# A change to a kernel

A Trainium2 kernel in raw Bass. Each change is traced through the code before it is run; then its result is given, and at the end why.

## The inputs

From the reference program:

~~~python
kernel_name = 'mk_recurrent_d1_jaxref_r8_073b31'
_drawn_inputs = setup_inputs
def setup_inputs(seed: int=0):
    np.random.seed(seed)
    _w = jnp.asarray
    def _L0_attn_setup():
        import jax, jax.numpy as jnp
        import numpy as np
        D_MODEL = 256
        NHEAD = 16
        LN_EPS = 1e-05
        key = jax.random.key(seed)
        ks = jax.random.split(key, 6)
        scale = 1.0 / np.sqrt(D_MODEL)
        return {'x': jax.random.normal(ks[0], (4, 512, D_MODEL), dtype=jnp.float32), 'Wq': jax.random.normal(ks[1], (D_MODEL, D_MODEL), dtype=jnp.float32) * scale, 'Wv': jax.random.normal(ks[2], (D_MODEL, D_MODEL), dtype=jnp.float32) * scale, 'Wg': jax.random.normal(ks[3], (D_MODEL, D_MODEL), dtype=jnp.float32) * scale, 'Wo': jax.random.normal(ks[4], (D_MODEL, D_MODEL), dtype=jnp.float32) * scale, 'beta': jnp.full((NHEAD,), -0.2, dtype=jnp.float32), 'ln_g': jnp.ones((D_MODEL,), dtype=jnp.float32), 'ln_b': jnp.zeros((D_MODEL,), dtype=jnp.float32)}
    _L0_attn_in = _L0_attn_setup()
    def _L0_ffn_setup():
        import jax, jax.numpy as jnp
        import numpy as np
        NUM_EXPERTS = 8
        TOP_K = 2
        key = jax.random.key(seed)
        ks = jax.random.split(key, 5)
        B, L, D, H = (2, 256, 256, 512)
        return {'layer_input': jax.random.normal(ks[0], (B, L, D), jnp.float32), 'router_weight': jax.random.normal(ks[1], (NUM_EXPERTS, D), jnp.float32) * 0.02, 'w_in': jax.random.normal(ks[2], (NUM_EXPERTS, 2 * H, D), jnp.float32) * 0.02, 'w_out': jax.random.normal(ks[3], (NUM_EXPERTS, D, H), jnp.float32) * 0.02, 'bias': jax.random.normal(ks[4], (D,), jnp.float32) * 0.02}
    _L0_ffn_in = _L0_ffn_setup()
    _d = {'L0_attn_x': _L0_attn_in['x'], 'L0_attn_Wq': _L0_attn_in['Wq'], 'L0_attn_Wv': _L0_attn_in['Wv'], 'L0_attn_Wg': _L0_attn_in['Wg'], 'L0_attn_Wo': _L0_attn_in['Wo'], 'L0_attn_beta': _L0_attn_in['beta'], 'L0_attn_ln_g': _L0_attn_in['ln_g'], 'L0_attn_ln_b': _L0_attn_in['ln_b'], 'L0_ffn_router_weight': _L0_ffn_in['router_weight'], 'L0_ffn_w_in': _L0_ffn_in['w_in'], 'L0_ffn_w_out': _L0_ffn_in['w_out'], 'L0_ffn_bias': _L0_ffn_in['bias']}
    _x0 = _d['L0_attn_x']
    _d['L0_attn_x'] = jax.random.normal(jax.random.fold_in(jax.random.key(seed), 1), (8, 512, 256), dtype=_x0.dtype)
    del _x0
    return _d
def setup_inputs(seed=0):
    import zlib
    import numpy as np
    out = dict(_drawn_inputs(seed))
    spreads = {'L0_attn_beta': (-0.20000000298023224, 0.6),
     'L0_attn_ln_g': (1.0, 0.6),
     'L0_attn_ln_b': (0.0, 0.8)}
    factors = {'L0_attn_Wq': 6.976,
     'L0_attn_Wv': 6.883,
     'L0_attn_Wg': 7.312,
     'L0_attn_Wo': 6.877,
     'L0_ffn_router_weight': 8.0,
     'L0_ffn_w_in': 8.0,
     'L0_ffn_w_out': 8.0,
     'L0_ffn_bias': 37.82}
    for name, (base, spread) in spreads.items():
        noise = np.random.default_rng([zlib.crc32(name.encode()), seed]).standard_normal(out[name].shape)
        drawn = base * np.exp(spread * noise) if base else spread * noise
        out[name] = jnp.asarray(drawn.astype(out[name].dtype))
    for name, factor in factors.items():
        out[name] = (out[name] * factor).astype(out[name].dtype)
    return out
~~~

## The kernel

This version passes the check below. Parts that the changes do not touch are left out, as marked.

~~~python
from contextlib import ExitStack
import numpy as np
import concourse.bass as bass
from concourse import mybir
F32, F16, I32 = mybir.dt.float32, mybir.dt.float16, mybir.dt.int32
ALU, ACT, AX = mybir.AluOpType, mybir.ActivationFunctionType, mybir.AxisListType
P = 128
B, S, D = 8, 512, 256
T = B * S
NT = T // P
KD = D // P
TPC = S // P
CH = B
# ... lines 14 to 21 stand in the diff
META = 4
ROW = D + META
EW = KD * 2 * HID + KH * D
EARLY = CH - 2
PIECES = 4
# ... lines 27 to 32 stand in the diff
GROUPS = 2
GT = NT // GROUPS
GC = CH // GROUPS
WSCALE = 16.0
EPS = 1e-5
MASKED = -3.0e38
ROWS_OUT = TOPK * T
NO_ROW = float(ROWS_OUT + 1)
# ... lines 41 to 43 left out
def repeat(eng, peeled, end, stride, body):
    for i in range(0, peeled, stride):
        body(i)
    with eng.Fori(peeled, end - stride + 1, stride) as i:
        body(i)
def build(nc, x, wq, wv, wg, wo, beta, ln_g, ln_b, router, w_exp, bias, out):
    ctx = ExitStack()
    with ctx:
        def sb(name, shape, dt=F32):
            return ctx.enter_context(nc.sbuf_tensor(name, shape, dt))
        def sem(name):
            return ctx.enter_context(nc.semaphore(name))
        slots_dram = nc.dram_tensor("slots_dram", (SLOTS, ROW), F32).ap()
        y_dram = nc.dram_tensor("y_dram", (ROWS_OUT, D), F32).ap()
        w_raw = sb("w_raw", [P, E * EW])
        w_hi = w_raw[:, 0:E * EW // 2].bitcast(F16)
        w_lo = w_raw[:, E * EW // 2:E * EW].bitcast(F16)
        xst = w_raw[:, E * EW - NT * D:E * EW].rearrange("p (t d) -> p t d", d=D)
        rows_raw = sb("rows_raw", [P, NT * ROW])
# ... lines 63 to 66 left out
        WORK = 5 * KD * S + STAGES * PIECE
        work = sb("work", [P, WORK])
        at = [0]
        def part(raw, words):
            at[0] += words
            return raw[:, at[0] - words:at[0]]
        def recurrence_buffers(raw):
            n = KD * S
            return (part(raw, n).rearrange("p (m n) -> p m n", m=KD),
                    part(raw, n).rearrange("p (m n) -> p m n", m=KD),
                    part(raw, n // 2).bitcast(F16).rearrange("p (m n) -> p m n", m=KD),
                    part(raw, n // 2).bitcast(F16).rearrange("p (m n) -> p m n", m=KD))
        z = part(work, KD * S).rearrange("p (j d) -> p j d", d=D)
        gate = part(work, KD * S).rearrange("p (m n) -> p m n", m=KD)
        x_early = work[:, at[0]:WORK].rearrange("p (t d) -> p t d", d=D)
        early_buffers = recurrence_buffers(work)
        wst = part(work, STAGES * PIECE).rearrange("p (s n) -> p s n", s=STAGES)
# ... lines 84 to 102 stand in the diff
                for _ in range(CH)]
        x_late = part(w_raw, (CH - X_EARLY) * TPC * D).rearrange("p (t d) -> p t d", d=D)
        late_buffers = recurrence_buffers(w_raw)
        assert at[0] <= E * EW
        res = [a[:, :, 0, :] for a in y_in]
        def x_of(c):
            return (x_early[:, c * TPC:(c + 1) * TPC, :] if c < X_EARLY else
                    x_late[:, (c - X_EARLY) * TPC:(c - X_EARLY + 1) * TPC, :])
        at[0] = (E - 3) * EW // 2
# ... lines 112 to 123 left out
        blk_s, blk_row_f, blk_e8 = [routing((BLOCKS,), "b") for _ in range(3)]
        tok_row = routing((NT,), "t")
        blk_of = routing((BLOCKS,), "b")
        top, least, pos = [[routing((NT,), "t") for c in range(TOPK)] for _ in range(3)]
        th = routing((NT,), "t")
        not_before = routing((P,), "k", dt=F16, words=P // 2)
        ones16 = routing((P,), "k", dt=F16, words=P // 2)
        n_blk_i = routing((E,), "e", dt=I32)
        n_e, n_blk, blk_end, region, base = [routing((E,), "e") for _ in range(5)]
# ... lines 133 to 139 stand in the diff
        cols = sb("cols", [P, 4, KD])
        neg_half = sb("neg_half", [P, TPC])
        spare = sb("spare", [P, 7])
# ... lines 143 to 152 stand in the diff
        AB = [bankA, bankB]
# ... lines 154 to 161 stand in the diff
        rt_loaded, wat_loaded, cols_loaded, bias_loaded = map(
            sem, ("rt_loaded", "wat_loaded", "cols_loaded", "bias_loaded"))
        wst_loaded = [sem(f"wst_loaded{i}") for i in range(STAGES)]
        consts, pool_step = sem("consts"), sem("pool_step")
        rt_hi, rt_split = sem("rt_hi"), sem("rt_split")
        lam_th, lam_ready, bias_halved = sem("lam_th"), sem("lam_ready"), sem("bias_halved")
        wat_hi_ready, wat_lo_ready = sem("wat_hi_ready"), sem("wat_lo_ready")
        bn_done, x_var, x_rstd, x_norm = map(sem, ("bn_done", "x_var", "x_rstd", "x_norm"))
        xt_ps, xt_hi_ready, xt_lo_ready = map(sem, ("xt_ps", "xt_hi_ready", "xt_lo_ready"))
        logits_done, route_step, chosen_ready, ranks_done = map(
            sem, ("logits_done", "route_step", "chosen_ready", "ranks_done"))
        tops_ready, th_ready, routed = map(sem, ("tops_ready", "th_ready", "routed"))
        blocks_ready, rows_scattered, pads_filled = map(
            sem, ("blocks_ready", "rows_scattered", "pads_filled"))
        v_ps, q_ps, g_ps, yt_ps, zt_ps, o_ps = map(
            sem, ("v_ps", "q_ps", "g_ps", "yt_ps", "zt_ps", "o_ps"))
        states_ready, prod_ready, ybn_done, y_var, y_rstd, z_ready = map(
            sem, ("states_ready", "prod_ready", "ybn_done", "y_var", "y_rstd", "z_ready"))
        w_ready, gate_ready, p_ready, p_hi_ready, p_lo_ready, s_ready = map(
# ... lines 181 to 193 stand in the diff
        stored = sem("stored")
        x_v = x.rearrange("(t p) d -> p t d", p=P)
        out_v = out.rearrange("(t p) d -> p t d", p=P)
        y_v = y_dram.rearrange("(t p c) d -> p t c d", p=P, c=TOPK)
        slots_v = slots_dram.rearrange("(n p) r -> p n r", p=P)
        w_exp_v = w_exp.rearrange("p (n w) -> p n w", w=PIECE)
        block = ctx.enter_context(nc.Block())
        @block.sync
        def _(sp):
            def load_x(g):
                for i in range(2):
                    if not isinstance(g, int) or g >= 2:
                        sp.wait_ge(x_loaded[i], g * 8)
                    sp.dma_start(xst[:, bass.ds(g * TPC + i * TPC, TPC), :],
                                 x_v[:, bass.ds(g * TPC + i * TPC, TPC), :]).then_inc(x_loaded[i], 16)
            repeat(sp, 2, CH, 2, load_x)
            def load_w(c):
                for i in range(PIECES):
                    if not isinstance(c, int) or c * PIECES + i >= STAGES:
                        sp.wait_ge(w_lo_ready, c * PIECES + (i + 1 - STAGES))
                    sp.dma_start(wst[:, i % STAGES, :], w_exp_v[:, bass.ds(c * PIECES + i, 1), :].rearrange(
                        "p a w -> p (a w)")).then_inc(wst_loaded[i % STAGES], 16)
# ... lines 216 to 252 stand in the diff
                if c < X_POOL:
                    sp.wait_ge(pool_added, c + 1)
                else:
                    sp.wait_ge(dve_added, c + 1 - X_POOL)
                sp.dma_start(out_v[:, c * TPC:(c + 1) * TPC, :], res[c]).then_inc(stored, 16)
            sp.wait_ge(stored, 16 * CH)
        @block.gpsimd
        def _(pool):
            n = [0]
            def step(ins):
                n[0] += 1
                ins.then_inc(pool_step, 1)
                pool.wait_ge(pool_step, n[0])
# ... lines 266 to 278 left out
            def rstd(i, var_ready, count, out_ready):
# ... lines 280 to 283 left out
                pool.tensor_tensor(stat[i][:, 2, :], stat[i][:, 2, :], stat[i][:, 1, :],
                                   ALU.mult).then_inc(out_ready, 1)
# ... lines 286 to 303 left out
            def scatter(first, end):
                for a in range(first, end):
                    slot, row = scatters[a]
                    if a % (TOPK * GT) == 0:
                        pool.wait_ge(routed, a // (TOPK * GT) + 1)
                    pool.indirect_dma_start(
                        out=slots_dram, out_offset=bass.IndirectOffsetOnAxis(slot, 0),
                        in_=row, in_offset=None,
                        bounds_check=SLOTS - 1, oob_is_err=False).then_inc(rows_scattered, 16)
            done = SCATTERS_FIRST
            scatter(0, done)
            for c in range(EARLY):
                if c >= 1:
                    pool.wait_ge(z_ready, c)
                rstd(0, y_var, c + 1, y_rstd)
                end = min(done + SCATTERS_EACH, N_SCATTERS)
# ... lines 320 to 366 stand in the diff
                pool.tensor_tensor(res[c], res[c], x_of(c), ALU.add).then_inc(pool_added, 1)
            def sum_y(c):
                pool.wait_ge(y_loaded[c], 16)
                pool.tensor_tensor(res[c], y_in[c][:, :, 0, :], y_in[c][:, :, 1, :], ALU.add)\
                    .then_inc(pool_sum, 1)
            for c in range(EARLY, CH):
                pool.wait_ge(z_ready, c)
                rstd(0, y_var, c + 1, y_rstd)
                if c == EARLY:
# ... lines 376 to 380 left out
        def _(act):
            act.dma_start(rt_st[:, :, :], router).then_inc(rt_loaded, 16)
# ... lines 383 to 390 left out
            act.activation(rt[:, :, 0, :], rt_st[:, :, :], ACT.Copy, scale=WSCALE).then_inc(rt_hi, 1)
            def norm_x(g):
                i = g % AHEAD
                act.wait_ge(x_rstd, g + 1)
                for j in range(g * TPC, (g + 1) * TPC):
                    last = act.activation(rows[:, j, 0:D], xst[:, j, :], ACT.Identity,
                                          bias=stat[i][:, 2, j % TPC:j % TPC + 1],
                                          scale=stat[i][:, 1, j % TPC:j % TPC + 1])
                last.then_inc(x_norm, 1)
            def high_xt(g, i):
                act.wait_ge(xt_ps, g + 1)
                act.activation(xnT[:, g, 0:KD, :], AB[i][:, :, :], ACT.Copy).then_inc(xt_hi_ready, 1)
            def route_gates(g):
                tiles = slice(g * GT, (g + 1) * GT)
                act.wait_ge(tops_ready, g + 1)
                act.activation(th[:, tiles], th[:, tiles], ACT.Tanh, scale=0.5 / WSCALE).then_inc(th_ready, 1)
            norm_x(0)
            act.wait_ge(cols_loaded, 48)
            act.activation(cols[:, 3, :], cols[:, 0, :], ACT.Tanh, scale=0.5).then_inc(lam_th, 1)
# ... lines 410 to 420 left out
            def affine(c, buffers=early_buffers):
                _, w, _, _ = buffers
                act.wait_ge(zt_ps, c)
                if not isinstance(c, int) or c >= 2:
                    act.wait_ge(p_lo_ready, KD * (c - 1))
                for m in range(KD):
                    act.activation(w[:, m, :], bankD[:, m, :], ACT.Identity, bias=cols[:, 2, m:m + 1],
                                   scale=cols[:, 1, m:m + 1]).then_inc(w_ready, 1)
            def split_p(c, buffers=early_buffers):
                _, w, p_hi, _ = buffers
                if not isinstance(c, int) or c >= 2:
                    act.wait_ge(o_ps, c - 1)
                for m in range(KD):
                    act.wait_ge(p_ready, KD * (c - 1) + m + 1)
                    act.activation(p_hi[:, m, :], w[:, m, :], ACT.Copy).then_inc(p_hi_ready, 1)
            def convert_w(c, i):
                act.wait_ge(wst_loaded[i % STAGES], c * (PIECES // STAGES * 16) + (i // STAGES * 16 + 16))
                act.activation(w_hi[:, bass.ds((c * PIECES + i) * PIECE, PIECE)], wst[:, i % STAGES, :],
                               ACT.Copy, scale=WSCALE).then_inc(w_hi_ready, 1)
            def keep_s(c):
                act.wait_ge(o_ps, c)
                act.activation(s_all[:, bass.ds(c * TPC - TPC, TPC), :].rearrange("p t d -> p (t d)"),
                               bankC[:, :, :].rearrange("p a b -> p (a b)"), ACT.Copy,
                               scale=1.0 / WSCALE).then_inc(s_ready, 1)
            def silu_moe(*chunks):
                for c in chunks:
# ... lines 447 to 450 left out
                    act.activation(res[c], res[c], ACT.Silu).then_inc(moe_silu, 1)
            def recur(c, convert=True, between=(), buffers=early_buffers, last_early=False):
# ... lines 453 to 459 left out
                act.activation(gate, bankC[:, :, :], ACT.Silu, scale=1.0 / WSCALE).then_inc(gate_ready, 1)
# ... lines 461 to 469 left out
                for j in range(TPC):
                    last = act.activation(z[:, j, :], bankD[:, j // 2, j % 2 * D:j % 2 * D + D],
                                          ACT.Identity, bias=stat[0][:, 2, j:j + 1],
                                          scale=stat[0][:, 1, j:j + 1])
                last.then_inc(z_ready, 1)
                if later:
                    keep_s(c)
            def high_slots(b, i, first):
                act.wait_ge(slot_t_ps, b + 1)
# ... lines 479 to 509 stand in the diff
            split_p(CH, late_buffers)
            silu_moe(*range(len(SUMS_POOL) + 1, CH))
        @block.vector
        def _(dve):
            n = [0]
# ... lines 515 to 532 left out
            def low_xt(g, i):
                dve.wait_ge(xt_hi_ready, g + 1)
                dve.tensor_tensor(xnT[:, g, KD:2 * KD, :], AB[i][:, :, :], xnT[:, g, 0:KD, :],
                                  ALU.subtract).then_inc(xt_lo_ready, 1)
# ... lines 537 to 539 left out
            dve.scalar_tensor_tensor(rt[:, :, 1, :], rt_st[:, :, :], WSCALE, rt[:, :, 0, :],
                                     ALU.mult, ALU.subtract).then_inc(rt_split, 1)
# ... lines 542 to 546 left out
            def choose(g):
                tiles = slice(g * GT, (g + 1) * GT)
# ... lines 549 to 563 left out
                dve.tensor_tensor(chosen[:, g, :, :].rearrange("p e t -> p t e"), oh[0][:, tiles, :],
                                  oh[1][:, tiles, :], ALU.add).then_inc(chosen_ready, 1)
# ... lines 566 to 574 left out
            def place(g):
                tiles = slice(g * GT, (g + 1) * GT)
# ... lines 577 to 589 left out
                dve.tensor_scalar(rows[:, tiles, D + 2], th[:, tiles], -0.5 / WSCALE, 0.5 / WSCALE,
                                  ALU.mult, ALU.add).then_inc(routed, 1)
                if g == 0:
                    step(dve.tensor_tensor(base[:, :], region[:, :], run[:, 0, :, GT - 1], ALU.add))
            for g in range(CH):
# ... lines 595 to 597 left out
                if g == GC:
                    choose(0)
                    dve.wait_ge(wat_hi_ready, 1)
                    dve.scalar_tensor_tensor(wat_lo[:, :, :, :], wat_st, WSCALE, wat_hi[:, :, :, :],
                                             ALU.mult, ALU.subtract).then_inc(wat_lo_ready, 1)
# ... lines 603 to 606 left out
            def count_blocks():
# ... lines 608 to 612 left out
                step(dve.tensor_tensor_scan(blk_end[:, :], seg[:, 0, 1:E + 1], n_blk[:, :], 0.0,
                                            ALU.mult, ALU.add))
            def list_blocks():
                by_block = [P, BLOCKS, E]
                step(dve.tensor_tensor(blk_le[:, :, :], blk_end[:, :].unsqueeze(1).to_broadcast(by_block),
                                       blk_of[:, :].unsqueeze(2).to_broadcast(by_block), ALU.is_le))
                dve.tensor_tensor(blk_n[:, :, :], blk_le[:, :, :],
                                  n_blk[:, :].unsqueeze(1).to_broadcast(by_block), ALU.mult)
                step(dve.tensor_reduce(blk_e8[:, :], blk_le[:, :, :], AX.X, ALU.add))
                step(dve.tensor_reduce(blk_s[:, :], blk_n[:, :, :], AX.X, ALU.add))
# ... lines 623 to 634 stand in the diff
                states, _, _, _ = buffers
                later = not isinstance(c, int) or c >= 1
                dve.wait_ge(v_ps, c + 1)
                if later:
                    dve.wait_ge(yt_ps, c)
                for m in range(KD):
                    last = dve.tensor_tensor_scan(states[:, m, :], cols[:, 3, m:m + 1].to_broadcast([P, S]),
                                                  bankA[:, m, :], 0.0, ALU.mult, ALU.add)
# ... lines 643 to 648 left out
                dve.scalar_tensor_tensor(states, bankB[:, :, :], 1.0 / WSCALE ** 2, states,
                                         ALU.mult, ALU.mult).then_inc(prod_ready, 1)
# ... lines 651 to 671 left out
                for i in range(PIECES if convert else 0):
                    dve.wait_ge(w_hi_ready, c * PIECES + (i + 1))
                    piece = bass.ds((c * PIECES + i) * PIECE, PIECE)
                    dve.scalar_tensor_tensor(w_lo[:, piece], wst[:, i % STAGES, :], WSCALE, w_hi[:, piece],
                                             ALU.mult, ALU.subtract).then_inc(w_lo_ready, 1)
            def times_gate(c, buffers):
                _, w, p_hi, p_lo = buffers
                for m in range(KD):
# ... lines 680 to 682 left out
                    dve.tensor_tensor(w[:, m, :], w[:, m, :], gate[:, m, :], ALU.mult).then_inc(p_ready, 1)
                for m in range(KD):
                    dve.wait_ge(p_hi_ready, KD * (c - 1) + m + 1)
                    dve.tensor_tensor(p_lo[:, m, :], w[:, m, :], p_hi[:, m, :], ALU.subtract)\
                       .then_inc(p_lo_ready, 1)
            repeat(dve, 2, EARLY, 1, recur)
            dve.wait_ge(rows_scattered, 16 * N_SCATTERS)
            def low_slots(b, i):
# ... lines 691 to 731 stand in the diff
                   .then_inc(moe_sum, 1)
            def finish(c):
                dve.wait_ge(moe_silu, c + 1)
                if c < CH - 1:
                    dve.wait_ge(s_ready, c + 1)
                    dve.tensor_tensor(res[c], res[c], s_all[:, c * TPC:(c + 1) * TPC, :], ALU.mult)\
# ... lines 738 to 743 left out
            def add_x(c):
                dve.wait_ge(gated, c + 1)
                dve.wait_ge(x_early_loaded, 16 * X_EARLY)
                dve.wait_ge(x_late_loaded, 16)
                dve.tensor_tensor(res[c], res[c], x_of(c), ALU.add).then_inc(dve_added, 1)
# ... lines 749 to 764 left out
        def _(pe):
            def three(out_ap, pairs, hi_l, lo_l, hi_r, lo_r):
                todo = [(a(k), b(k)) for k in pairs for a, b in ((hi_l, hi_r), (hi_l, lo_r), (lo_l, hi_r))]
                for n, (lhsT, rhs) in enumerate(todo):
                    last = pe.matmul(out_ap, lhsT, rhs, start=(n == 0), stop=(n == len(todo) - 1))
                return last
# ... lines 771 to 816 left out
            project_half(bankC, 2, 0, 1).then_inc(g_ps, 1)
            for g in range(CH - 3, CH):
                route_x(g).then_inc(logits_done, 1)
            def transpose_z(c, after_blocks=False):
                pe.wait_ge(z_ready, c)
                if after_blocks:
                    pe.wait_ge(slot_lo_ready, BLOCKS)
# ... lines 824 to 828 left out
            def project_out(c, buffers):
                _, _, p_hi, p_lo = buffers
                pe.wait_ge(p_lo_ready, KD * c)
# ... lines 832 to 838 left out
            def recur(c, after_blocks=False, buffers=early_buffers, last=False):
                states, _, _, _ = buffers
# ... lines 841 to 843 left out
                project(bankB, 0, c).then_inc(q_ps, 1)
# ... lines 845 to 848 left out
                if later:
                    project(bankC, 2, c).then_inc(g_ps, 1)
# ... lines 851 to 862 left out
                    pe.wait_ge(gate_ready, c + 1)
                    project_out(c, buffers)
            project(bankA, 1, 0).then_inc(v_ps, 1)
            count_ranks(1)
            repeat(pe, 1, EARLY - 1, 1, recur)
# ... lines 868 to 928 stand in the diff
                recur(c, c == EARLY, late_buffers, c == CH - 1)
            transpose_z(CH)
            project_out(CH, late_buffers)
_OUT_SHAPE = (B, S, D)
def kernel(L0_attn_x, L0_attn_Wq, L0_attn_Wv, L0_attn_Wg, L0_attn_Wo, L0_attn_beta, L0_attn_ln_g,
# ... lines 934 to 961 left out
~~~

## The check

Each version is built for the chip and then run in the instruction-level simulator with its race detector on. The run must end, and the outputs must be finite and agree with the reference within bounds. A version can fail by a data race, a semaphore race, a deadlock, NaN or inf, wrong values, a read of memory that it has not written, or a refusal by the build. The simulator fills memory that was never written with NaN and refuses most reads of bytes that still belong to an earlier tile.

## Change 1, to the kernel above

~~~diff
--- before.py
+++ after.py
@@ -14,8 +14,7 @@
 NH = 16
 E, HID, TOPK = 8, 512, 2
 KH = HID // P
-BLOCK = 256
-SB = BLOCK // P
+BLOCK = P
 BLOCKS = (TOPK * T + E * (BLOCK - 1)) // BLOCK
 REGION = T + BLOCK
 SLOTS = E * REGION + BLOCK
@@ -27,6 +26,8 @@
 PIECE = E * EW // (EARLY * PIECES)
 STAGES = 4
 X_EARLY = 7
+DEEP = 4
+PAIRS = BLOCKS // 2
 AHEAD = 4
 X_POOL = 6
 SUMS_POOL = (1, 2, 3, 4)
@@ -84,19 +85,19 @@
         assert at[0] == WORK and X_EARLY * TPC * D == WORK - 2 * KD * S
         wat_st = work[:, 0:4 * KD * D].rearrange("p (a k d) -> p a k d", a=4, k=KD)
         at[0] = 0
-        slot_in = [part(rows_raw, SB * ROW).rearrange("p (s r) -> p s r", r=ROW) for _ in range(2)]
+        slot_in = part(rows_raw, DEEP * ROW).rearrange("p (s r) -> p s r", r=ROW)
         xT = [part(rows_raw, KD * BLOCK).bitcast(F16).rearrange("p (q n) -> p q n", q=2 * KD)
               for _ in range(2)]
-        sil = [part(rows_raw, 2 * BLOCK).rearrange("p (m n) -> p m n", m=2) for _ in range(2)]
-        g32 = [part(rows_raw, 2 * BLOCK).rearrange("p (m n) -> p m n", m=2) for _ in range(2)]
+        sil = [part(rows_raw, KH * BLOCK).rearrange("p (m n) -> p m n", m=KH) for _ in range(2)]
+        g32 = [part(rows_raw, KH * BLOCK).rearrange("p (m n) -> p m n", m=KH) for _ in range(2)]
         g_hi = [part(rows_raw, KH * BLOCK // 2).bitcast(F16).rearrange("p (m n) -> p m n", m=KH)
                 for _ in range(2)]
         g_lo = [part(rows_raw, KH * BLOCK // 2).bitcast(F16).rearrange("p (m n) -> p m n", m=KH)
                 for _ in range(2)]
-        ys = [part(rows_raw, SB * D).rearrange("p (s d) -> p s d", d=D) for _ in range(2)]
+        ys = part(rows_raw, DEEP * D).rearrange("p (s d) -> p s d", d=D)
         half_bias = part(rows_raw, D)
-        is_first, gate_c, dest_f = [[part(rows_raw, SB) for _ in range(2)] for _ in range(3)]
-        dest = [part(rows_raw, SB).bitcast(I32) for _ in range(2)]
+        is_first, gate_c, dest_f = [[part(rows_raw, 2) for _ in range(2)] for _ in range(3)]
+        dest = [part(rows_raw, 2).bitcast(I32) for _ in range(2)]
         assert at[0] <= NT * ROW
         at[0] = 0
         y_in = [part(w_raw, TPC * TOPK * D).rearrange("p (t c d) -> p t c d", t=TPC, c=TOPK)
@@ -133,7 +134,7 @@
         assert at[0] <= E * EW // 2
         wat_hi = sb("wat_hi", [P, 4, KD, D], F16)
         wat_lo = sb("wat_lo", [P, 4, KD, D], F16)
-        rt_st = sb("rt_st", [P, KD, E])
+        rt_st = work[:, 4 * KD * D:4 * KD * D + KD * E].rearrange("p (k e) -> p k e", k=KD)
         rt = sb("rt", [P, KD, 2, E], F16)
         ident32 = sb("ident32", [P, P])
         fill32 = sb("fill32", [P, ROW])
@@ -143,10 +144,9 @@
         bn = [sb(f"bn{i}", [P, TPC, 6]) for i in range(AHEAD)]
         mv = [sb(f"mv{i}", [P, TPC, 2]) for i in range(AHEAD)]
         stat = [sb(f"stat{i}", [P, 3, TPC]) for i in range(AHEAD)]
-        pad_row = sb("pad_row", [1, E], I32)
         blk_e = sb("blk_e", [P, BLOCKS])
-        blk_off = sb("blk_off", [1, BLOCKS], I32)
-        blk_row = sb("blk_row", [1, BLOCKS], I32)
+        blk_table = sb("blk_table", [65, BLOCKS], I32)
+        blk_off, blk_row, pad_row = blk_table[0:1, :], blk_table[32:33, :], blk_table[64:65, 0:E]
         pos_i = [sb(f"pos_i{c}", [P, NT], I32) for c in range(TOPK)]
         bankA, bankB, bankC, bankD = [
             ctx.enter_context(nc.psum_tensor(f"bank{n}", [P, 2, 512], F32)) for n in "ABCD"]
@@ -154,8 +154,8 @@
         logits_ps = bankD[:, 0, 0:NT * E].rearrange("p (t e) -> p t e", t=NT)
         rank_ps = bankD[:, 1, 0:E * NT].rearrange("p (g e t) -> p g e t", g=GROUPS, e=E)
         total_ps = bankD[:, 1, E * NT:2 * E * NT].rearrange("p (g e t) -> p g e t", g=GROUPS, e=E)
-        slots_ps = [bankD[:, i, :].rearrange("p (k n) -> p k n", k=KD) for i in range(2)]
-        first_slots_ps = bankB[:, 0, :].rearrange("p (k n) -> p k n", k=KD)
+        slots_ps = [bankD[:, i, 0:KD * BLOCK].rearrange("p (k n) -> p k n", k=KD) for i in range(2)]
+        first_slots_ps = bankB[:, 0, 0:KD * BLOCK].rearrange("p (k n) -> p k n", k=KD)
         def slots_ps_of(b, i):
             return first_slots_ps if isinstance(b, int) and b == 0 else slots_ps[i]
         x_loaded = [sem(f"x_loaded{i}") for i in range(2)]
@@ -181,13 +181,13 @@
             sem, ("w_ready", "gate_ready", "p_ready", "p_hi_ready", "p_lo_ready", "s_ready"))
         w_hi_ready, w_lo_ready = sem("w_hi_ready"), sem("w_lo_ready")
         x_early_loaded, x_late_loaded = sem("x_early_loaded"), sem("x_late_loaded")
-        slot_loaded = [sem(f"slot_loaded{i}") for i in range(2)]
+        slot_loaded = [sem(f"slot_loaded{i}") for i in range(DEEP)]
         slot_t_ps, slot_hi_ready, slot_lo_ready, h_ps, y_ps, y_sb = map(
             sem, ("slot_t_ps", "slot_hi_ready", "slot_lo_ready", "h_ps", "y_ps", "y_sb"))
         sil_ready, g_ready, g_hi_ready, g_split = map(
             sem, ("sil_ready", "g_ready", "g_hi_ready", "g_split"))
         meta_ready = sem("meta_ready")
-        y_scattered = [sem(f"y_scattered{i}") for i in range(2)]
+        y_scattered = [sem(f"y_scattered{i}") for i in range(DEEP)]
         y_loaded = [sem(f"y_loaded{c}") for c in range(CH)]
         pool_sum, moe_sum, moe_silu, gated, pool_added, dve_added = map(
             sem, ("pool_sum", "moe_sum", "moe_silu", "gated", "pool_added", "dve_added"))
@@ -216,37 +216,42 @@
             for c in range(3):
                 load_w(c)
             sp.wait_ge(blocks_ready, 1)
-            no_tokens = fill32[:, :].unsqueeze(1).to_broadcast([P, SB, ROW])
-            sp.dma_start(slots_v[:, E * REGION // P:, :], no_tokens).then_inc(pads_filled, 16)
+            sp.dma_start(slots_v[:, E * REGION // P, :], fill32[:, :]).then_inc(pads_filled, 16)
             for e in range(E):
                 row = sp.value_load(pad_row[0:1, e:e + 1], min_val=0, max_val=SLOTS - BLOCK)
-                sp.dma_start(slots_dram[bass.ds(row, BLOCK), :].rearrange("(s p) r -> p s r", p=P),
-                             no_tokens).then_inc(pads_filled, 16)
+                sp.dma_start(slots_dram[bass.ds(row, BLOCK), :], fill32[:, :]).then_inc(pads_filled, 16)
             with sp.Fori(3, EARLY) as c:
                 load_w(c)
             sp.wait_ge(pads_filled, 16 * (E + 1))
             sp.wait_ge(rows_scattered, 16 * N_SCATTERS)
             def load_slots(b, i):
-                if not isinstance(b, int) or b >= 2:
-                    sp.wait_ge(slot_t_ps, b - 1)
-                    sp.wait_ge(meta_ready, b - 1)
                 row = sp.value_load(blk_row[0:1, bass.ds(b, 1)], min_val=0, max_val=E * REGION // P)
-                sp.dma_start(slot_in[i], slots_v[:, bass.ds(row, SB), :]).then_inc(slot_loaded[i], 16)
-            def two(b):
-                load_slots(b, 0)
-                load_slots(b + 1, 1)
-                for c in range(b - 2, min(b, X_EARLY)) if isinstance(b, int) and b >= 2 else ():
-                    if c == 0:
-                        sp.wait_ge(w_lo_ready, EARLY * PIECES)
-                        sp.wait_ge(p_lo_ready, KD * (EARLY - 1))
-                    tiles = slice(c * TPC, (c + 1) * TPC)
-                    sp.dma_start(x_early[:, tiles, :], x_v[:, tiles, :]).then_inc(x_early_loaded, 16)
-            repeat(sp, X_EARLY + 3, BLOCKS - 1, 2, two)
-            load_slots(BLOCKS - 1, (BLOCKS - 1) % 2)
+                sp.dma_start(slot_in[:, i, :], slots_v[:, bass.ds(row, 1), :].rearrange(
+                    "p a r -> p (a r)")).then_inc(slot_loaded[i], 16)
+            def load_pair(b, half, n_blocks=2):
+                if not isinstance(b, int) or b >= DEEP:
+                    sp.wait_ge(slot_t_ps, b - 2)
+                    sp.wait_ge(meta_ready, b - 2)
+                for j in range(n_blocks):
+                    load_slots(b + j, 2 * half + j)
+            load_pair(0, 0)
+            load_pair(2, 1)
+            for b in range(4, 2 * X_EARLY + 4, 2):
+                load_pair(b, b // 2 % 2)
+                c = b // 2 - 2
+                if c == 0:
+                    sp.wait_ge(w_lo_ready, EARLY * PIECES)
+                    sp.wait_ge(p_lo_ready, KD * (EARLY - 1))
+                tiles = slice(c * TPC, (c + 1) * TPC)
+                sp.dma_start(x_early[:, tiles, :], x_v[:, tiles, :]).then_inc(x_early_loaded, 16)
+            with sp.Fori(2 * X_EARLY + 4, BLOCKS - 4, 4) as b:
+                load_pair(b, 1)
+                load_pair(b + 2, 0)
+            load_pair(BLOCKS - 1, PAIRS % 2, 1)
             sp.wait_ge(y_ps, BLOCKS)
             sp.dma_start(x_late, x_v[:, X_EARLY * TPC:, :]).then_inc(x_late_loaded, 16)
-            sp.wait_ge(y_scattered[0], 16 * SB * ((BLOCKS + 1) // 2))
-            sp.wait_ge(y_scattered[1], 16 * SB * (BLOCKS // 2))
+            for i in range(DEEP):
+                sp.wait_ge(y_scattered[i], 16 * ((BLOCKS - i + DEEP - 1) // DEEP))
             for c in range(CH):
                 sp.dma_start(y_in[c], y_v[:, c * TPC:(c + 1) * TPC, :, :]).then_inc(y_loaded[c], 16)
             for c in range(CH):
@@ -320,47 +325,53 @@
                 scatter(done, end)
                 done = end
             n_meta = n[0]
-            def meta(b, i, first):
-                pool.wait_ge(slot_loaded[i], b * 8 + 16 if i == 0 else b * 8 + 8)
-                if not first:
-                    pool.wait_ge(y_sb, b - 1)
-                    pool.wait_ge(y_scattered[i], b * 16 if i == 0 else b * 16 - 16)
-                e_b = blk_e[:, bass.ds(b, 1)].to_broadcast([P, SB])
-                pool.tensor_tensor(is_first[i][:, :], slot_in[i][:, :, D], e_b, ALU.subtract)\
+            def meta(q, half, again, n_blocks=2):
+                b, w = q * 2, n_blocks
+                slots = slice(2 * half, 2 * half + w)
+                for i in range(2 * half, 2 * half + w):
+                    pool.wait_ge(slot_loaded[i], q * 8 + (16 - 8 * half))
+                if again:
+                    pool.wait_ge(y_sb, b - 2)
+                    for i in range(2 * half, 2 * half + 2):
+                        pool.wait_ge(y_scattered[i], q * 8 - 8 * half)
+                pool.tensor_tensor(is_first[half][:, 0:w], slot_in[:, slots, D], blk_e[:, bass.ds(b, w)],
+                                   ALU.subtract).then_inc(pool_step, 1)
+                pool.wait_ge(pool_step, q * 3 + n_meta + 1)
+                pool.tensor_tensor(spare[:, half:half + 1], spare[:, 6:7], spare[:, 6:7], ALU.add)
+                pool.tensor_scalar(is_first[half][:, 0:w], is_first[half][:, 0:w], 0.0, None, ALU.is_equal)\
                     .then_inc(pool_step, 1)
-                pool.wait_ge(pool_step, b * 3 + n_meta + 1)
-                pool.tensor_tensor(spare[:, i:i + 1], spare[:, 6:7], spare[:, 6:7], ALU.add)
-                pool.tensor_scalar(is_first[i][:, :], is_first[i][:, :], 0.0, None, ALU.is_equal)\
-                    .then_inc(pool_step, 1)
-                pool.wait_ge(pool_step, b * 3 + n_meta + 2)
-                pool.tensor_tensor(gate_c[i][:, :], slot_in[i][:, :, D + 1], is_first[i][:, :], ALU.mult)
-                pool.tensor_tensor(dest_f[i][:, :], slot_in[i][:, :, D + 3], is_first[i][:, :], ALU.subtract)\
-                    .then_inc(pool_step, 1)
-                pool.wait_ge(pool_step, b * 3 + n_meta + 3)
-                pool.tensor_tensor(gate_c[i][:, :], gate_c[i][:, :], slot_in[i][:, :, D + 2], ALU.add)
-                pool.tensor_copy(dest[i][:, :], dest_f[i][:, :]).then_inc(meta_ready, 1)
-            def scatter_y(b, i):
-                pool.wait_ge(y_sb, b + 1)
-                pool.wait_ge(meta_ready, b + 1)
-                pool.tensor_tensor(spare[:, 2 + i:3 + i], spare[:, 6:7], spare[:, 6:7], ALU.add)
-                for s in range(SB):
-                    pool.indirect_dma_start(
-                        out=y_dram, out_offset=bass.IndirectOffsetOnAxis(dest[i][:, s:s + 1], 0),
-                        in_=ys[i][:, s, :], in_offset=None,
-                        bounds_check=ROWS_OUT - 1, oob_is_err=False).then_inc(y_scattered[i], 16)
+                pool.wait_ge(pool_step, q * 3 + n_meta + 2)
+                pool.tensor_tensor(gate_c[half][:, 0:w], slot_in[:, slots, D + 1], is_first[half][:, 0:w],
+                                   ALU.mult)
+                pool.tensor_tensor(dest_f[half][:, 0:w], slot_in[:, slots, D + 3], is_first[half][:, 0:w],
+                                   ALU.subtract).then_inc(pool_step, 1)
+                pool.wait_ge(pool_step, q * 3 + n_meta + 3)
+                pool.tensor_tensor(gate_c[half][:, 0:w], gate_c[half][:, 0:w], slot_in[:, slots, D + 2],
+                                   ALU.add)
+                pool.tensor_copy(dest[half][:, 0:w], dest_f[half][:, 0:w]).then_inc(meta_ready, 2)
+            def scatter_y(q, j, half):
+                pool.wait_ge(y_sb, q * 2 + j + 1)
+                pool.wait_ge(meta_ready, q * 2 + 2)
+                pool.tensor_tensor(spare[:, 2 + j:3 + j], spare[:, 6:7], spare[:, 6:7], ALU.add)
+                i = 2 * half + j
+                pool.indirect_dma_start(
+                    out=y_dram, out_offset=bass.IndirectOffsetOnAxis(dest[half][:, j:j + 1], 0),
+                    in_=ys[:, i, :], in_offset=None,
+                    bounds_check=ROWS_OUT - 1, oob_is_err=False).then_inc(y_scattered[i], 16)
+            def scatter_pair(q, half, again=True, next_blocks=2):
+                scatter_y(q, 0, half)
+                meta(q + 1, 1 - half, again, next_blocks)
+                scatter_y(q, 1, half)
             pool.wait_ge(rows_scattered, 16 * N_SCATTERS)
-            meta(0, 0, True)
-            meta(1, 1, True)
-            scatter_y(0, 0)
-            with pool.Fori(2, BLOCKS - 2, 2) as b:
-                meta(b, 0, False)
-                scatter_y(b - 1, 1)
-                meta(b + 1, 1, False)
-                scatter_y(b, 0)
-            meta(BLOCKS - 1, 0, False)
-            scatter_y(BLOCKS - 2, 1)
-            scatter_y(BLOCKS - 1, 0)
-            n[0] += 3 * BLOCKS
+            meta(0, 0, False)
+            scatter_pair(0, 0, False)
+            with pool.Fori(1, PAIRS - 3, 2) as q:
+                scatter_pair(q, 1)
+                scatter_pair(q + 1, 0)
+            scatter_pair(PAIRS - 2, 1)
+            scatter_pair(PAIRS - 1, 0, next_blocks=1)
+            scatter_y(PAIRS, 0, PAIRS % 2)
+            n[0] += 3 * (PAIRS + 1)
             pool.wait_ge(x_early_loaded, 16 * X_EARLY)
             def add_x(c):
                 pool.wait_ge(gated, c + 1)
@@ -479,31 +490,29 @@
                 if not first:
                     act.wait_ge(h_ps, b * 2 - 2)
                 act.activation(xT[i][:, 0:KD, :], slots_ps_of(b, i), ACT.Copy).then_inc(slot_hi_ready, 1)
-            def halves(b, i, before, last=False):
-                for j in range(2):
-                    if j == 1 and not last:
-                        high_slots(b + 1, 1 - i, before == 0)
-                    act.wait_ge(h_ps, b * 2 + j + 1)
-                    if before >= 1:
-                        act.wait_ge(g_ready, b * 2 - 1 + j)
-                    act.activation(sil[j], AB[j][:, :, 0:BLOCK], ACT.Silu,
-                                   scale=1.0 / WSCALE).then_inc(sil_ready, 1)
-                    act.wait_ge(g_ready, b * 2 + j + 1)
-                    if before >= 2:
-                        act.wait_ge(y_ps, b - 1)
-                    act.activation(g_hi[i][:, 2 * j:2 * j + 2, :], g32[j], ACT.Copy)\
-                       .then_inc(g_hi_ready, 1)
+            def hidden_act(b, i, before, last=False):
+                act.wait_ge(h_ps, b * 2 + 1)
+                if before >= 2:
+                    act.wait_ge(g_ready, b - 1)
+                act.activation(sil[i], AB[i][:, 0, :].rearrange("p (m n) -> p m n", m=KH), ACT.Silu,
+                               scale=1.0 / WSCALE).then_inc(sil_ready, 1)
+                if not last:
+                    high_slots(b + 1, 1 - i, before == 0)
+                act.wait_ge(g_ready, b + 1)
+                if before >= 2:
+                    act.wait_ge(y_ps, b - 1)
+                act.activation(g_hi[i], g32[i], ACT.Copy).then_inc(g_hi_ready, 1)
             repeat(act, 1, EARLY - 1, 1, recur)
             recur(EARLY - 1, last_early=True)
             act.dma_start(half_bias, bias).then_inc(bias_loaded, 16)
-            halves(0, 0, 0)
+            hidden_act(0, 0, 0)
             act.wait_ge(bias_loaded, 16)
             act.activation(half_bias, half_bias, ACT.Copy, scale=0.5).then_inc(bias_halved, 1)
-            halves(1, 1, 1)
+            hidden_act(1, 1, 1)
             with act.Fori(2, BLOCKS - 2, 2) as b:
-                halves(b, 0, 2)
-                halves(b + 1, 1, 2)
-            halves(BLOCKS - 1, 0, 2, last=True)
+                hidden_act(b, 0, 2)
+                hidden_act(b + 1, 1, 2)
+            hidden_act(BLOCKS - 1, 0, 2, last=True)
             recur(EARLY, False, (0,), late_buffers)
             recur(CH - 1, False, SUMS_POOL, late_buffers)
             affine(CH, late_buffers)
@@ -623,12 +632,11 @@
                 step(dve.tensor_tensor(blk_row_f[:, :], blk_of[:, :], blk_s[:, :], ALU.subtract))
                 step(dve.scalar_tensor_tensor(blk_row_f[:, :], blk_e8[:, :], float(REGION // BLOCK),
                                               blk_row_f[:, :], ALU.mult, ALU.add))
-                dve.tensor_scalar(blk_row[:, :], blk_row_f[0:1, :], float(SB), float(E * REGION // P),
-                                  ALU.mult, ALU.min)
+                dve.tensor_scalar(blk_row, blk_row_f[32:33, :], float(E * REGION // P), None, ALU.min)
                 step(dve.tensor_single_scalar(blk_e8[:, :], blk_e8[:, :], float(E - 1), ALU.min))
-                dve.tensor_single_scalar(blk_off[:, :], blk_e8[0:1, :], float(EW), ALU.mult)
+                dve.tensor_single_scalar(blk_off, blk_e8[0:1, :], float(EW), ALU.mult)
                 dve.tensor_single_scalar(blk_e[:, :], blk_e8[:, :], -16.0, ALU.add)
-                dve.tensor_tensor(pad_row[:, :], region[0:1, :], n_e[0:1, :], ALU.add)\
+                dve.tensor_tensor(pad_row, region[64:65, :], n_e[64:65, :], ALU.add)\
                    .then_inc(blocks_ready, 1)
             dve.wait_ge(lam_ready, 1)
             def recur(c, convert=True, buffers=early_buffers):
@@ -691,41 +699,42 @@
                 dve.wait_ge(slot_hi_ready, b + 1)
                 dve.tensor_tensor(xT[i][:, KD:2 * KD, :], slots_ps_of(b, i), xT[i][:, 0:KD, :],
                                   ALU.subtract).then_inc(slot_lo_ready, 1)
-            def half(b, i, j):
-                dve.wait_ge(sil_ready, b * 2 + j + 1)
-                dve.scalar_tensor_tensor(g32[j], sil[j], 1.0 / WSCALE, AB[j][:, :, BLOCK:2 * BLOCK],
+            def product(b, i):
+                dve.wait_ge(sil_ready, b + 1)
+                dve.wait_ge(h_ps, b * 2 + 2)
+                dve.scalar_tensor_tensor(g32[i], sil[i], 1.0 / WSCALE,
+                                         AB[i][:, 1, :].rearrange("p (m n) -> p m n", m=KH),
                                          ALU.mult, ALU.mult).then_inc(g_ready, 1)
-                dve.wait_ge(g_hi_ready, b * 2 + j + 1)
-                dve.tensor_tensor(g_lo[i][:, 2 * j:2 * j + 2, :], g32[j], g_hi[i][:, 2 * j:2 * j + 2, :],
-                                  ALU.subtract).then_inc(g_split, 1)
-            def gate_y(b, i, first):
+            def product_low(b, i):
+                dve.wait_ge(g_hi_ready, b + 1)
+                dve.tensor_tensor(g_lo[i], g32[i], g_hi[i], ALU.subtract).then_inc(g_split, 1)
+            def gate_y(b, q, j, first):
                 dve.wait_ge(y_ps, b + 1)
-                dve.wait_ge(meta_ready, b + 1)
+                dve.wait_ge(meta_ready, q * 2 + 2)
                 if not first:
-                    dve.wait_ge(y_scattered[i], b * 16 if i == 0 else b * 16 - 16)
-                for s in range(SB):
-                    last = dve.scalar_tensor_tensor(ys[i][:, s, :], bankC[:, i, s * D:s * D + D],
-                                                    gate_c[i][:, s:s + 1], half_bias,
-                                                    ALU.mult, ALU.add)
-                last.then_inc(y_sb, 1)
-            def halves(b, i, last=False):
-                half(b, i, 0)
+                    dve.wait_ge(y_scattered[j], b * 4 - 4 * j)
+                half = j // 2
+                dve.scalar_tensor_tensor(ys[:, j, :], bankC[:, b % 2 if isinstance(b, int) else j % 2, 0:D],
+                                         gate_c[half][:, j % 2:j % 2 + 1], half_bias,
+                                         ALU.mult, ALU.add).then_inc(y_sb, 1)
+            def one_block(b, i, before=None, last=False):
                 if not last:
                     low_slots(b + 1, 1 - i)
-                half(b, i, 1)
+                product(b, i)
+                if before is not None:
+                    gate_y(*before)
+                product_low(b, i)
             low_slots(0, 0)
-            halves(0, 0)
-            halves(1, 1)
+            one_block(0, 0)
             dve.wait_ge(bias_halved, 1)
-            gate_y(0, 0, True)
-            with dve.Fori(2, BLOCKS - 2, 2) as b:
-                halves(b, 0)
-                gate_y(b - 1, 1, False)
-                halves(b + 1, 1)
-                gate_y(b, 0, False)
-            halves(BLOCKS - 1, 0, True)
-            gate_y(BLOCKS - 2, 1, False)
-            gate_y(BLOCKS - 1, 0, False)
+            for b in range(1, DEEP + 1):
+                one_block(b, b % 2, (b - 1, (b - 1) // 2, b - 1, True))
+            one_block(DEEP + 1, 1, (DEEP, DEEP // 2, 0, False))
+            with dve.Fori(DEEP // 2 + 1, PAIRS - 1, 2) as q:
+                for j in range(DEEP):
+                    one_block(q * 2 + j, j % 2, (q * 2 + (j - 1), q + (j - 1) // 2, (j + 1) % DEEP, False))
+            one_block(BLOCKS - 1, 0, (BLOCKS - 2, PAIRS - 1, (BLOCKS - 2) % DEEP, False), last=True)
+            gate_y(BLOCKS - 1, PAIRS, (BLOCKS - 1) % DEEP, False)
             def sum_y(c):
                 dve.wait_ge(y_loaded[c], 16)
                 dve.tensor_tensor(res[c], y_in[c][:, :, 0, :], y_in[c][:, :, 1, :], ALU.add)\
@@ -868,61 +877,63 @@
             recur(EARLY - 1, last=True)
             def weights_at(b):
                 return pe.value_load(blk_off[0:1, bass.ds(b, 1)], min_val=0, max_val=(E - 1) * EW)
-            def transpose_slots(b, i, first):
-                pe.wait_ge(slot_loaded[i], b * 8 + 16 if i == 0 else b * 8 + 8)
+            def transpose_slots(b, j, loaded, first):
+                i = j % 2
+                pe.wait_ge(slot_loaded[j], loaded)
                 if not first:
                     pe.wait_ge(slot_lo_ready, b - 1)
                 for k in range(KD):
-                    for s in range(SB):
-                        last = pe.transpose(slots_ps_of(b, i)[:, k, s * P:s * P + P],
-                                            slot_in[i][:, s, k * P:k * P + P], ident32[:, :])
+                    last = pe.transpose(slots_ps_of(b, i)[:, k, :], slot_in[:, j, k * P:k * P + P],
+                                        ident32[:, :])
                 last.then_inc(slot_t_ps, 1)
-            def hidden(b, i, j, off, first):
-                if not first:
-                    pe.wait_ge(g_ready, b * 2 - 1 + j)
-                for m in (2 * j, 2 * j + 1):
-                    for half in range(2):
-                        col = half * HID + m * P
-                        last = three(AB[j][:, m % 2, half * BLOCK:half * BLOCK + BLOCK], range(KD),
-                                     lambda k: w_hi[:, bass.ds(off + (k * 2 * HID + col), P)],
-                                     lambda k: w_lo[:, bass.ds(off + (k * 2 * HID + col), P)],
-                                     lambda k: xT[i][:, k, :],
-                                     lambda k: xT[i][:, KD + k, :])
+            def hidden(i, half, off):
+                for m in range(KH):
+                    col = half * HID + m * P
+                    last = three(AB[i][:, half, m * BLOCK:m * BLOCK + BLOCK], range(KD),
+                                 lambda k: w_hi[:, bass.ds(off + (k * 2 * HID + col), P)],
+                                 lambda k: w_lo[:, bass.ds(off + (k * 2 * HID + col), P)],
+                                 lambda k: xT[i][:, k, :],
+                                 lambda k: xT[i][:, KD + k, :])
                 last.then_inc(h_ps, 1)
             def outputs(b, i, off, first):
-                pe.wait_ge(g_split, b * 2 + 2)
+                pe.wait_ge(g_split, b + 1)
                 if first:
                     pe.wait_ge(s_ready, EARLY - 1)
                 else:
                     pe.wait_ge(y_sb, b - 1)
-                for s in range(SB):
-                    last = three(bankC[:, i, s * D:s * D + D], range(KH),
-                                 lambda k: g_hi[i][:, k, s * P:s * P + P],
-                                 lambda k: g_lo[i][:, k, s * P:s * P + P],
-                                 lambda k: w_hi[:, bass.ds(off + (KD * 2 * HID + k * D), D)],
-                                 lambda k: w_lo[:, bass.ds(off + (KD * 2 * HID + k * D), D)])
-                last.then_inc(y_ps, 1)
-            def one_block(b, i, first=False, last=False, second=False):
+                three(bankC[:, i, 0:D], range(KH),
+                      lambda k: g_hi[i][:, k, :],
+                      lambda k: g_lo[i][:, k, :],
+                      lambda k: w_hi[:, bass.ds(off + (KD * 2 * HID + k * D), D)],
+                      lambda k: w_lo[:, bass.ds(off + (KD * 2 * HID + k * D), D)]).then_inc(y_ps, 1)
+            def one_block(b, i, j, loaded, first=False, last=False, second=False):
                 off = weights_at(b)
                 pe.wait_ge(slot_lo_ready, b + 1)
-                hidden(b, i, 0, off, first)
+                if not first and not second:
+                    pe.wait_ge(g_ready, b - 1)
+                hidden(i, 0, off)
                 if first:
                     pe.wait_ge(z_ready, EARLY)
                 if not last:
-                    transpose_slots(b + 1, 1 - i, first)
-                hidden(b, i, 1, off, first)
+                    transpose_slots(b + 1, j, loaded, first)
+                hidden(i, 1, off)
                 if not first:
-                    outputs(b - 1, 1 - i, weights_at(b - 1), second)
-            transpose_slots(0, 0, True)
+                    outputs(b - 1, 1 - i, weights_at(b - 1), second or (isinstance(b, int) and b == 2))
+            def loaded_of(b):
+                return b // DEEP * 16 + 16
+            transpose_slots(0, 0, 16, True)
             pe.wait_ge(w_lo_ready, EARLY * PIECES)
-            one_block(0, 0, first=True)
-            one_block(1, 1, second=True)
-            with pe.Fori(2, BLOCKS - 2, 2) as b:
-                one_block(b, 0)
-                one_block(b + 1, 1)
-            one_block(BLOCKS - 1, 0, last=True)
+            one_block(0, 0, 1, loaded_of(1), first=True)
+            one_block(1, 1, 2, loaded_of(2), second=True)
+            for b in range(2, DEEP + 2):
+                one_block(b, b % 2, (b + 1) % DEEP, loaded_of(b + 1))
+            with pe.Fori(DEEP + 2, BLOCKS - 4, DEEP) as b:
+                for n in range(DEEP):
+                    j = (DEEP + 2 + n + 1) % DEEP
+                    one_block(b + n, n % 2, j, b * 4 + (4 * (n + 1) - 4 * j + 16))
+            one_block(BLOCKS - 1, 0, 0, 0, last=True)
             outputs(BLOCKS - 1, 0, weights_at(BLOCKS - 1), False)
-            pe.wait_ge(g_ready, 2 * BLOCKS)
+            pe.wait_ge(g_ready, BLOCKS)
             pe.wait_ge(y_sb, BLOCKS)
             project(bankA, 1, EARLY).then_inc(v_ps, 1)
             for c in range(EARLY, CH):
~~~

### Trace

1. Hunks in order.
 - Constants: `BLOCK = P`, `SB` gone, `DEEP = 4`, `PAIRS = BLOCKS // 2`.
 - `rows_raw` parts: four-deep `slot_in` and `ys`; `sil`, `g32` per block; two-wide `is_first`, `gate_c`, `dest_f`, `dest`.
 - `rt_st` moves into `work`; `blk_off`, `blk_row`, `pad_row` become rows 0, 32, 64 of `blk_table`.
 - `slots_ps` narrows to 256 columns; `slot_loaded`, `y_scattered` become four semaphores each.
 - SP: pad fills, slot loads by pair, x_early loads, final waits.
 - Pool: `meta` by pair, `scatter_y` by block.
 - ACT: `hidden_act`. DVE: block tables, `product`, `product_low`, `gate_y`. PE: `transpose_slots`, `hidden`, `outputs`, unrolled by four.

2. Numbers. BLOCKS = (8192 + 8·127)//128 = 71, PAIRS = 35, REGION = 4224 (33 blocks), SLOTS = 33920, slots_v has 265 rows. Sum of ceil(n_e/128) is at most 71, so the block list suffices.

3. Space. `rows_raw` parts: 1040 + 512 + 1024 + 1024 + 512 + 512 + 1024 + 256 + 12 + 4 = 5920 words, under 8320. Named tensors: before, rt_st 64 + pad_row 32 + three of 156 = 564 bytes; after, blk_table 284 + blk_e 284 = 568. With each padded to 32 bytes both come to 576. The routing scratch grows by 32·E words each for `blk_le` and `blk_n` plus some per-block vectors; its allocator and the rest of its sum are left out, so `assert at[0] <= E * EW // 2` cannot be totalled.

4. `rt_st` at work[2048:2064]. Who else holds those bytes early? `wat_st` ends at 2048, `wst` starts at 5120; the owner is the early `states`. Its first writer is the DVE scan in `recur(0)`, after DVE's own `rt_split`, which reads ACT's `rt[:, :, 0, :]`. The wait before that line is left out, but it is the consumer of `rt_hi`. The x_early load comes far later. No conflict appears.

5. `blk_table` operands. `blk_row_f[32:33]` to row 32; `region[64:65]` with `n_e[64:65]` to row 64. Both SBUF inputs start in the same quadrant, so the Trainium skill's hazard for a Vector instruction with inputs in different quadrants is not met. The tables are full [P] tensors computed alike on all partitions, so rows 32 and 64 hold the same values. `blk_row` is capped at 264, the filler row group; `slots_v[:, 264, :]` is [128, 260], matching `fill32`. Pads cover n_e to n_e+127, enough for a last partial block, and stay inside 4224.

6. SP pairs. (0,0), (2,1), then b = 4..16 with half b//2%2, then Fori 18, 22, ..., 66 doing halves 1 and 0 (66/2 = 33 odd), finally block 70 in half 35%2 = 1, slot 2 = 70%4. Can a slot be overwritten while read? `wait_ge(slot_t_ps, b - 2)` and `wait_ge(meta_ready, b - 2)` cover blocks b-4 and b-3, the former occupants. Both consumers of `slot_loaded[i]` have then passed their waits, so two DMAs never share one count.

7. x_early. Chunk 0 is loaded after `slot_t_ps` ≥ 2, which PE reaches after `recur(EARLY - 1)`, with the `w_lo_ready` and `p_lo_ready` waits kept; chunks 1 and on come at b = 6 and later. The old code issued chunk 0 behind the same count of 2, so no load moved earlier.

8. Pool. meta(q): slot_loaded target q·8+16-8·half gives 16, 16, 32, 32 for q = 0..3. For `again`, q = 2 waits y_sb ≥ 2 and y_scattered[0,1] ≥ 16; q = 35 waits 272 = 17·16, and slots 2 and 3 have had blocks 2..66 and 3..67, 17 each. So `dest` and `gate_c` are free. Loop q = 1, 3, ..., 31 runs metas to 33; the tail runs 34 and 35: 36 metas, and `n[0] += 3 * (PAIRS + 1)` = 108 agrees. `meta_ready` steps by 2, and all its waits are even. The chained steps still wait `pool_step` between dependent operations.

9. PE loads. `loaded_of` gives 16 for blocks 1..3, 32 for 4..6. Fori b = 6..66: b = 6 gives block 7, j 3, 24+4-12+16 = 32; block 8, j 0, 48; block 9, 48; block 10, j 2, 48. Each equals b//4·16+16. The last trip transposes 67..70, and block 70 follows with `last=True`.

10. PSUM reuse. `hidden(i, 0)` for block b waits g_ready ≥ b-1, meaning product(b-2), which itself waited `sil_ready` and read AB[i][:,1]; both banks of AB[i] are free. ACT reads bank 0 while PE writes bank 1: separate 2 KiB banks. Does a start flag damage a neighbour? Four m groups share a bank, but `three` finishes each group before the next starts, and clearing bits leaves data. Block 0's slots sit in bankB; block 1 writes bankB after `slot_lo_ready` ≥ 2. `outputs(b)` writes bankC[b%2] after y_sb ≥ b-1, that is gate_y(b-2); for blocks 0 and 1 it waits `s_ready` instead. slots_ps: transpose of b waits slot_lo_ready ≥ b-1, block b-2's reader.

11. SBUF reuse. sil[i]: ACT waits g_ready ≥ b-1. g_hi[i]: y_ps ≥ b-1, outputs(b-2). g32[i]: for ACT's read, DVE has already waited g_hi_ready ≥ b-1 in product_low(b-2); for DVE's own read there, product(b) waits sil_ready ≥ b+1, which follows hidden(b) on PE, issued after the g_split ≥ b-1 wait of outputs(b-2). xT: h_ps ≥ 2b before block b+1 is written, both halves of b-1 done. product's two reads are `sil` in SBUF and one PSUM tensor, legal.

12. DVE gate_y. Python trips cover blocks 0..4; Fori q = 3, 5, ..., 33 with j = 0 treats block 5 at pair 2, slot 1; j = 3 treats block 8, pair 4, slot 0. Thresholds: block 4, 16; block 5, 20-4 = 16; block 70, slot 2, 272. The register case uses bankC[j%2], right because slot and block share parity.

13. Is there a cycle? DVE in block b waits y_ps ≥ b before product_low(b). PE's outputs(b-1) needs g_split ≥ b (done in DVE block b-1), hidden(b) and transpose(b+1). The latter needs a load whose meta_ready ≥ 2q came from meta(q-1), which stands behind scatter_y(q-2, 0), already satisfied. meta(q+1) sits between the two scatters of pair q and needs only y_sb ≥ 2q. The chain always points backwards.

14. Ends. y_scattered totals: slots 0..2 get 18, slot 3 gets 17; the formula gives 18, 18, 18, 17. `g_ready` and `y_sb` reach 71 once per block.

15. No fault stands in the printed lines. The riskiest new access is the two-wide `meta` rewriting `gate_c` and `dest`, closed by `pool.wait_ge(y_sb, b - 2)` with the y_scattered waits. What stays open is the unseen routing sum and the extra value loads. The forecast is a pass.

Verdict before the run: it passes the check (chance of passing: 79 in 100).

### Result

The version passed the check. It also gave the right result on a Trainium2 chip.

## Why change 1 passed

A near version failed with a semaphore race:

~~~text
SemaphoreRace: Pool (I-1041) waits for semaphore $161 slot_loaded3 >= 8, which can be met part-way through SP (I-331) (incremented it to 16): on hardware the wait may pass before all of it has landed.
~~~

From that version to this one:

~~~diff
--- before.py
+++ after.py
@@ -330,9 +330,9 @@
                 slots = slice(2 * half, 2 * half + w)
                 for i in range(2 * half, 2 * half + w):
-                    pool.wait_ge(slot_loaded[i], q * 8 + (16 - 16 * half))
+                    pool.wait_ge(slot_loaded[i], q * 8 + (16 - 8 * half))
                 if again:
                     pool.wait_ge(y_sb, b - 2)
                     for i in range(2 * half, 2 * half + 2):
-                        pool.wait_ge(y_scattered[i], q * 8 - 16 * half + 8 * half)
+                        pool.wait_ge(y_scattered[i], q * 8 - 8 * half)
                 pool.tensor_tensor(is_first[half][:, 0:w], slot_in[:, slots, D], blk_e[:, bass.ds(b, w)],
                                    ALU.subtract).then_inc(pool_step, 1)
~~~

Two blocks share one Pool `meta`, and each slot's count rises by 16 per four blocks, so a wrong offset for odd pairs would be easy to write. `pool.wait_ge(slot_loaded[i], q * 8 + (16 - 8 * half))` gives 16, 16, 32, 32 for q = 0 to 3. Each is the full total of the load that fills the slot.

The near version had `16 - 16 * half`. For q = 1, half = 1, slots 2 and 3 are awaited at 8 + 0 = 8. The message names `slot_loaded3 >= 8`, met part-way through SP (I-331), which brings the count to 16. The waiting Pool (I-1041) is likely the q = 1 `meta`. Slot 2 had the same threshold; the message does not name it.

The deciding rule is in the Trainium skill's DMA page: only the full 16 means that all data landed, and a lower value does not tell which bytes have. The message says the same. Pool could then have read stale `slot_in` columns.

The other altered line is inert: `- 16 * half + 8 * half` equals `- 8 * half`.

The kernel before the change was protected by `b * 8 + 16 if i == 0 else b * 8 + 8`, which gives 16 at b = 1. PE's `loaded_of(b)` also lands on multiples of 16.

The trace in hindsight. The forecast was right. Step 8 decided it by working out the load counts as 16, 16, 32, 32; with the near version's offset the second would be 8. Step 13 is false in "needs only y_sb ≥ 2q": `meta(q + 1)` also waits on `slot_loaded`, and on `y_scattered` when `again` is set. Its loads wait for `slot_t_ps` 2q, PE's transposes up to block 2q-1, and for `meta_ready` 2q, already given by meta(q-1); its `y_scattered` waits name scatters that Pool issued for pair q-1 and before. So those waits also point backwards. The pass settles the doubt left in step 3 about the unseen routing sum, as far as the build goes, and the extra value loads of step 15. Step 4 rested on a left-out wait before the `rt_split` line.

To carry over. When DMA loads are regrouped over more slots with one semaphore each, work out every wait threshold for the first use of each slot and each half, and check that it is the full multiple of 16 of the load being consumed.
